# A change to a kernel

A Trainium2 kernel in raw Bass. Each change is traced through the code before it is run; then its result is given, and at the end why.

## The inputs

From the reference program:

~~~python
kernel_name = 'mk_metaformer_d1_conv_nhwc256_r2_0e5ce5'
~~~

The reference program's inputs, by name, type and shape:

~~~text
x: float32 [1, 192, 192, 128]
L0_conv_l_pair: float32 [1, 192, 192, 128]
L0_conv_protein_pair: float32 [1, 192, 192, 128]
L0_conv_inter_pair: float32 [1, 192, 192, 128]
L0_conv_z_mask: float32 [1, 192, 192]
L0_conv_ln_g: float32 [128]
L0_conv_ln_b: float32 [128]
L0_conv_lnc_g: float32 [64]
L0_conv_lnc_b: float32 [64]
L0_conv_Wg1: float32 [128, 64]
L0_conv_bg1: float32 [64]
L0_conv_Wg2: float32 [128, 64]
L0_conv_bg2: float32 [64]
L0_conv_Wg3: float32 [128, 64]
L0_conv_bg3: float32 [64]
L0_conv_W1: float32 [128, 64]
L0_conv_b1: float32 [64]
L0_conv_W2: float32 [128, 64]
L0_conv_b2: float32 [64]
L0_conv_W3: float32 [128, 64]
L0_conv_b3: float32 [64]
L0_conv_Wend: float32 [128, 128]
L0_conv_bend: float32 [128]
L0_conv_Wsum: float32 [64, 128]
L0_conv_bsum: float32 [128]
L0_ffn_Wr: float32 [128, 8]
L0_ffn_br: float32 [8]
L0_ffn_W1: float32 [8, 128, 256]
L0_ffn_b1: float32 [8, 256]
L0_ffn_W2: float32 [8, 256, 128]
L0_ffn_b2: float32 [8, 128]
L0_ffn_gamma: float32 [128]
L0_ffn_beta: float32 [128]
~~~

## The kernel

This version passes the check below. Parts that the changes do not touch are left out, as marked.

~~~python
from contextlib import ExitStack
import concourse.bass as bass
from concourse import mybir
F32 = mybir.dt.float32
F32R = mybir.dt.float32r
I32 = mybir.dt.int32
ALU = mybir.AluOpType
ACT = mybir.ActivationFunctionType
AX = mybir.AxisListType
P = 128
N = 192
CH = 128
HID = 64
BLOCK_A = 16
HALF_A = BLOCK_A // 2
NBLK = N // BLOCK_A
LOW = BLOCK_A
HIGH = HALF_A
TPB = LOW + HIGH
# ... lines 20 to 24 left out
FF = 256
# ... lines 26 to 38 left out
        self.eng, self.sem, self.count = eng, sem, 0
# ... lines 40 to 43 left out
def load_tiles(eng, dst, src, n, sem, tiles=(0, TPB)):
    lo, hi = tiles
    for t in range(lo, min(hi, LOW), HALF_A):
        eng.dma_start(dst[:, t:t + HALF_A, :],
                      src[bass.ds(BLOCK_A * n + t, HALF_A), 0:P, :].rearrange("a b c -> b a c")).then_inc(sem, 16)
# ... lines 49 to 57 left out
def ln_step(nc, dve, step, stepped, before, stats, work, channels, mulv, addv, rstd, shift, plus=0.0):
# ... lines 59 to 64 left out
        ins = v.tensor_tensor(work[:, 0:2, :].rearrange("p k w -> p w k"), stats[:, :, 1:3], stats[:, :, 4:6], ALU.add)
    elif step == 1:
        ins = v.tensor_tensor(diff, stats[:, :, 1], stats[:, :, 4], ALU.subtract)
    elif step == 2:
        ins = v.scalar_tensor_tensor(sq, diff, 0.25 * mulv, diff, ALU.mult, ALU.mult)
    elif step == 3:
        ins = v.scalar_tensor_tensor(var, m2, mulv / channels, sq, ALU.mult, ALU.add)
    elif step == 4:
        ins = v.tensor_scalar(var, var, addv, None, ALU.add)
    elif step == 5:
        ins = v.tensor_scalar(t.bitcast(I32), var.bitcast(I32), 1, None, ALU.arith_shift_right)
    elif step == 6:
        ins = v.tensor_scalar(y.bitcast(I32), t.bitcast(I32), -1.0, float(RSQRT_MAGIC), ALU.mult, ALU.add)
    elif step < 16:
        if step % 3 == 1:
            ins = v.tensor_tensor(t, y, y, ALU.mult)
        elif step % 3 == 2:
            ins = v.scalar_tensor_tensor(t, t, -0.5, var, ALU.mult, ALU.mult)
        else:
            ins = v.scalar_tensor_tensor(y, t, 1.5, y, ALU.add, ALU.mult)
    else:
        ins = v.scalar_tensor_tensor(shift, mean2, -0.5, y, ALU.mult, ALU.mult)
    ins.then_inc(stepped, 1)
def setup_parts(nc, d, s, ctx, ps):
    sb = lambda name, shape, dt=F32: ctx.enter_context(nc.sbuf_tensor(name, shape, dt))
    sem = lambda name: ctx.enter_context(nc.semaphore(name))
    zm_low = sb("zm_low", [P, N])
    zm_high = sb("zm_high", [64, N])
    ln_g, ln_b = sb("ln_g_col", [P, 1]), sb("ln_b_col", [P, 1])
    lnc_g, lnc_b = sb("lnc_g_col", [P, 1]), sb("lnc_b_col", [P, 1])
    fold = sb("fold", [P, P])
    foldc = sb("foldc", [HID, P])
    zeros = sb("zeros", [P, P])
    w_raw = sb("w_raw", [P, 512])
    ws_raw = sb("ws_raw", [P, CH])
# ... lines 100 to 120 stand in the diff
            sp.dma_start(dst, src).then_inc(loaded, 16)
    def scalar(act):
# ... lines 123 to 128 stand in the diff
                                base=0, pattern=[[-1, P]], channel_multiplier=1).then_inc(ident_made, 1)
        nc.gpsimd.memset(s["ones"][:], 1.0).then_inc(const_made, 1)
        nc.gpsimd.memset(zeros[:], 0.0).then_inc(const_made, 1)
        nc.gpsimd.memset(s["ws2"][:], 0.0).then_inc(const_made, 1)
# ... lines 133 to 138 stand in the diff
        chain.link(v.tensor_tensor(lnc_b[:], lnc_b[:], lnc_g[:], ALU.subtract))
        v.tensor_scalar(fold[:], zeros[:], ln_b[:, 0:1], 1.0 / CH, ALU.add, ALU.mult).then_inc(folds_made, 1)
        v.tensor_scalar(foldc[:], zeros[0:HID, :], lnc_b[0:HID, 0:1], 1.0 / HID, ALU.add, ALU.mult).then_inc(folds_made, 1)
        chain.link(v.tensor_scalar(bias_row[:, 0:512], bias_row[:, 0:512], 1.0 / CH, None, ALU.mult))
        v.tensor_scalar(bias_row[:, 512:640], bias_row[:, 512:640], 1.0 / HID, None, ALU.mult).then_inc(folds_made, 1)
        dve.wait_ge(folded, 1)
        v.scalar_tensor_tensor(s["w_all"][:], w_raw[:], ln_g[:, 0:1], ps[:, 0, :], ALU.mult, ALU.add)
        dve.wait_ge(folded, 2)
        for h in range(2):
            half = slice(HID * h, HID * h + HID)
            v.scalar_tensor_tensor(s["ws2"][half, CH * h:CH * h + CH], ws_raw[half, :], lnc_g[half, 0:1],
                                   ps[half, 1, 0:CH], ALU.mult, ALU.add)
        dve.wait_ge(zm_turned, 3)
        zt = s["mask"][:].rearrange("p (n u) -> p n u", u=TPB)
        v.tensor_copy(zt[:, :, 0:LOW], ps[:, 2, 0:N].rearrange("p (n u) -> p n u", u=BLOCK_A))
        for h in range(2):
            src = ps[64 * h:64 * h + 64, 3 + h, 0:N].rearrange("p (n u) -> p n u", u=BLOCK_A)
            ins = v.tensor_copy(zt[64 * h:64 * h + 64, :, LOW:TPB], src[:, :, HALF_A * h:HALF_A * h + HALF_A])
        ins.then_inc(mask_made, 1)
# ... lines 158 to 163 stand in the diff
            nc.tensor.transpose(ps[0:m, bank, 0:P], zm_low[:, cols], ident[:])
            nc.tensor.transpose(ps[0:m, bank, P:N], zm_high[:, cols], ident[0:64, 0:64]).then_inc(zm_turned, 1)
# ... lines 166 to 168 left out
        nc.tensor.matmul(ps[:, 1, 0:CH], foldc[:], ws_raw[0:HID, :], start=True, stop=False)
        nc.tensor.matmul(ps[:, 1, 0:CH], s["ones"][0:1, :], bias_row[:, 512:640], start=False, stop=True).then_inc(folded, 1)
    return sync, scalar, gpsimd, vector, tensor, mask_made
# ... lines 172 to 199 left out
    to = lambda name, rows=slice(0, P): bufs[name][rows].rearrange("p a c -> p (a c)")[:, cols]
# ... lines 201 to 205 left out
def project_phase(nc, d, s):
    with ExitStack() as ctx:
        sb = lambda name, shape, dt=F32: ctx.enter_context(nc.sbuf_tensor(name, shape, dt))
        sem = lambda name: ctx.enter_context(nc.semaphore(name))
# ... lines 210 to 218 left out
        q_out = sb("q_out", [P, TPB, HID])
        low_out = [sb("low_ab", [P, 2 * NCG, LOW, CC]), sb("low_pp", [P, NCG, LOW, CC]), sb("low_lp", [P, NCG, LOW, CC])]
        high_out = [sb("high_ab", [P, 2 * NCG, HIGH, CC]), sb("high_pp", [P, NCG, HIGH, CC]), sb("high_lp", [P, NCG, HIGH, CC])]
        psT = ctx.enter_context(nc.psum_tensor("psT_a", [P, 2, 512], F32))
        psZ = ctx.enter_context(nc.psum_tensor("psZ_a", [P, 3, 2, 512], F32))
        loaded = [sem(f"loaded_{name}") for name, _, _ in PASSES]
        statted, coefs_ready, own, pool_passed = sem("statted"), sem("coefs_ready"), sem("coef_stepped_a"), sem("pool_passed_a")
        q_made = sem("q_made")
# ... lines 227 to 233 stand in the diff
        srcs = [d[name] for name, _, _ in PASSES]
        def ahead(G, step, last):
# ... lines 236 to 244 left out
        def loops(eng, body):
            body(0, False)
            with eng.Fori(1, NBLK - 1) as n:
                body(n, False)
            body(NBLK - 1, True)
        @block.sync
        def _(sp):
            def load_operands(a_lo, a_hi, blocks):
                for i in range(3):
                    sp.wait_ge(stored[i], 48 * blocks)
                for dst, src in group_loads(s["operands"], d, 0, a_lo, a_hi):
                    sp.dma_start(dst, src).then_inc(s["operands_loaded"][0], 16)
# ... lines 257 to 260 left out
            def body(n, last):
                for i in range(len(PASSES)):
                    if not last:
                        sp.wait_ge(turned, NG_A * n + PASS_END[i])
                        load_tiles(sp, tiles_in[i], srcs[i], n + 1, loaded[i])
                    if i < 3:
                        sp.wait_ge(multiplied, NG_A * n + PASS_END[i])
                        dst = (d["s_ab"], d["s_pp"], d["s_lp"])[i]
                        sp.dma_start(dst[0:P, :, bass.ds(CC * BLOCK_A * n, CC * BLOCK_A)],
                                     low_out[i][:].rearrange("p g a c -> p g (a c)")).then_inc(stored[i], 16)
                        for h in range(2):
                            sp.dma_start(dst[P:N, :, bass.ds(CC * BLOCK_A * n + CC * HALF_A * h, CC * HALF_A)],
                                         high_out[i][64 * h:64 * h + 64].rearrange("p g a c -> p g (a c)")
                                         ).then_inc(stored[i], 16)
                    else:
                        if last:
                            load_operands(N - BLOCK_A, N, NBLK)
                        sp.wait_ge(q_made, QG * (n + 1))
                        sp.dma_start(d["s_q"][bass.ds(n, 1)].rearrange("o p c -> (o p) c"),
                                     q_out[:].rearrange("p t c -> p (t c)")).then_inc(stored[3], 16)
            body(0, False)
            with sp.Fori(1, NBLK - 1) as n:
# ... lines 283 to 291 stand in the diff
            count, (i, g, t0, size) = ahead(G, 3, last)
            if g == 0:
                wait(coefs_ready, len(PASSES) * (n + count // NG_A) + i + 1)
            for t in which(i, t0, size):
                ins = engine_op(tiles_in[i][:, t, :], coef[i][:, 0, t:t + 1], coef[i][:, 1, t:t + 1])
            ins.then_inc(sem_out, 1)
        @block.scalar
        def _(act):
            def op(x, r, b):
                return nc.scalar.activation(x, x, ACT.Identity, bias=b, scale=r)
            def copy_turned(n, count, grp):
                i, g, t0, size = grp
                act.wait_ge(turned, NG_A * n + count + 1)
                need(act, projected, NG_A * n + count - 1)
                nc.scalar.copy(xT[:, count % 2, 0:size * P], psT[:, count % 2, 0:size * P]).then_inc(copied, 1)
            def body(n, last):
                for G, (i, g, t0, size) in enumerate(GROUPS_A):
                    norm(act.wait_ge, op, normed_act, n, G, act_tiles, last)
# ... lines 310 to 322 left out
            for G in (-3, -2, -1):
                norm(act.wait_ge, op, normed_act, 0, G, act_tiles, False)
# ... lines 325 to 327 left out
        def _(pool):
# ... lines 329 to 332 left out
            def times_ab3(n, g):
# ... lines 334 to 337 left out
                nc.gpsimd.tensor_tensor(q_out[:, tiles, :], ip_prod[:, g % 4, :].rearrange("p (t c) -> p t c", t=4),
                                        ab3[:, tiles, :], ALU.mult).then_inc(q_made, 1)
            def body(n, last):
                for G, (i, g, t0, size) in enumerate(GROUPS_A):
                    norm(wait, op, normed_pool, n, G, pool_tiles, last)
                    if i == 0:
                        pool.wait_ge(gated, NG_A * n + G + 1)
                        gates = sig[:, G % 2, 0:size * 3 * HID].rearrange("p (t c) -> p t c", t=size)
                        zm = s["mask"][:, bass.ds(TPB * n + t0, size)].unsqueeze(2).broadcast_to([P, size, 3 * HID])
                        nc.gpsimd.tensor_tensor(gates, gates, zm, ALU.mult).then_inc(masked, 1)
# ... lines 348 to 352 left out
            for G in (-3, -2, -1):
                norm(wait, op, normed_pool, 0, G, pool_tiles, False)
            pool.wait_ge(mask_made, 1)
# ... lines 356 to 359 left out
        def _(pe):
# ... lines 361 to 364 left out
            def turn(n, count, grp):
# ... lines 366 to 371 left out
                ins.then_inc(turned, 1)
            def body(n, last):
                for G, (i, g, t0, size) in enumerate(GROUPS_A):
# ... lines 375 to 377 left out
                    pe.wait_ge(copied, NG_A * n + G + 1)
# ... lines 379 to 384 left out
            pe.wait_ge(mask_made, 1)
            loops(pe, body)
        @block.vector
        def _(dve):
# ... lines 389 to 398 left out
            def coef_step(n, i, step):
# ... lines 400 to 407 left out
                elif step == LN_STEPS:
                    dve.wait_ge(own, before + LN_STEPS)
                    v.tensor_scalar(coef[i][:, 1, :], coef[i][:, 1, :], 1.0, None, ALU.add).then_inc(own, 1)
# ... lines 411 to 414 left out
            def body(n, last):
                for G, (i, g, t0, size) in enumerate(GROUPS_A):
# ... lines 417 to 436 left out
                    if i == 0:
# ... lines 438 to 441 left out
                        v.tensor_tensor(ab3[:, t0:t0 + size, :], z[:, :, 2 * HID:3 * HID], gate[:, :, 2 * HID:3 * HID],
                                        ALU.mult).then_inc(multiplied, 1)
                    else:
                        z = psZ[:, G % 3, 0, :].rearrange("p (t c) -> p t c", t=size)[:, :, 0:HID]
                        gate = gate[:, 0:size * HID].rearrange("p (t c) -> p t c", t=size)
                        if i < 3:
                            v.tensor_tensor(out, z.rearrange("p t (g c) -> p t g c", c=CC),
                                            gate.rearrange("p t (g c) -> p t g c", c=CC), ALU.mult).then_inc(multiplied, 1)
                        else:
                            prod = ip_prod[:, g % 4, :].rearrange("p (t c) -> p t c", t=size)
                            v.tensor_tensor(prod, z, gate, ALU.mult).then_inc(multiplied, 1)
# ... lines 453 to 464 left out
def load_q(eng, d, s, n, k):
    lo, hi = CHUNKS[k]
    eng.dma_start(mix_buffers(s)[1][:, lo:hi, :].rearrange("p t c -> p (t c)"),
                  d["s_q"][bass.ds(n, 1), :, lo * HID:hi * HID].rearrange("o p c -> (o p) c")).then_inc(s["loaded_q"][k], 16)
def triangle_phase(nc, d, s):
    with ExitStack() as ctx:
        sb = lambda name, shape, dt=F32: ctx.enter_context(nc.sbuf_tensor(name, shape, dt))
        sem = lambda name: ctx.enter_context(nc.semaphore(name))
        sets = [s["operands"], {name: sb(name + "1", [P, N, CC]) for name in OPERANDS}]
        pp_low, ab1_low, ab1_high, ab2_low, lp_low, mov_high, sta_high = ([b[name] for b in sets] for name in OPERANDS)
        ab1T = sb("ab1T", [P, 2, N])
        psT = ctx.enter_context(nc.psum_tensor("psT_b", [P, 2, 512], F32))
        psO = ctx.enter_context(nc.psum_tensor("psO_b", [P, 4, 512], F32))
        loaded = s["operands_loaded"]
        turned, copied, summed, taken = sem("turned_b"), sem("copied_b"), sem("summed_b"), sem("taken_b")
        block = ctx.enter_context(nc.Block())
        def loops(eng, body):
            body(0, False)
            with eng.Fori(1, NCG // 2 - 1) as m:
                body(m, False)
            body(NCG // 2 - 1, True)
        @block.sync
        def _(sp):
            def body(m, last):
                for par in range(2):
                    g = 2 * m + par
                    need(sp, summed, CC * (g - 2) + CC if not isinstance(m, int) or m > 0 else 0)
                    if isinstance(m, int) and g == 0:
                        continue
                    for dst, src in group_loads(sets[par], d, g, 0, N):
# ... lines 495 to 500 stand in the diff
                for k, ch in enumerate(CHUNKS):
                    load_tiles(sp, mix_buffers(s)[0][:, p], d["x"], p, s["loaded_x"][p][k], ch)
        @block.tensor
        def _(pe):
            ident = s["ident"]
            def turn(m, par, c):
                C = CC * par + c
                if c == 0:
                    pe.wait_ge(loaded[par], 16 * N_LOADS * (m + 2 - par))
                need(pe, copied, 2 * CC * m + C - 1)
                lo, hi, t = ab1_low[par], ab1_high[par], psT[:, C % 2, :]
                nc.tensor.transpose(t[:, 0:P], lo[:, 0:P, c], ident[:])
                nc.tensor.transpose(t[:, P:N], hi[0:64, 0:P, c], ident[0:64, 0:64])
                nc.tensor.transpose(t[0:64, N:N + P], lo[:, P:N, c], ident[:])
                nc.tensor.transpose(t[0:64, N + P:2 * N], hi[0:64, P:N, c], ident[0:64, 0:64]).then_inc(turned, 1)
            def body(m, last):
                for C in range(2 * CC):
# ... lines 518 to 522 left out
                    pe.wait_ge(copied, 2 * CC * m + C + 1)
# ... lines 524 to 527 left out
                    for k, (sta, mov) in enumerate(steps):
                        nc.tensor.matmul(out[:, 0:N], sta[:, 0:P], mov, start=(k == 0), stop=(k == 2))
                    for h in range(2):
                        for k, (sta, mov) in enumerate(steps):
                            part = mov.rearrange("p (n u) -> p n u", u=BLOCK_A)[:, :, HALF_A * h:HALF_A * h + HALF_A]
                            ins = nc.tensor.matmul(out[64 * h:64 * h + 64, N:N + N // 2], sta[:, P:N], part,
# ... lines 534 to 538 left out
        def _(act):
            def body(m, last):
                for C in range(2 * CC):
                    par, c = divmod(C, CC)
                    act.wait_ge(turned, 2 * CC * m + C + 1)
                    need(act, summed, 2 * CC * m + C - 1)
                    nc.scalar.copy(ab1T[:, C % 2, :], psT[:, C % 2, 0:N])
                    nc.scalar.copy(sta_high[par][0:64, :, c], psT[0:64, C % 2, N:2 * N]).then_inc(copied, 1)
            loops(act, body)
        @block.vector
        def _(dve):
            tri = s["tri"][:].rearrange("p (n u) c -> p n u c", u=TPB)
            def body(m, last):
                for C in range(2 * CC):
                    dve.wait_ge(summed, 2 * CC * m + C + 1)
                    src = psO[:, C % 4, :]
                    at = bass.ds(2 * CC * m + C, 1)
                    nc.vector.tensor_copy(tri[:, :, 0:LOW, at].rearrange("p n u o -> p n (u o)"),
                                          src[:, 0:N].rearrange("p (n u) -> p n u", u=LOW))
                    nc.vector.tensor_copy(tri[:, :, LOW:TPB, at].rearrange("p n u o -> p n (u o)"),
                                          src[:, N:N + N // 2].rearrange("p (n u) -> p n u", u=HIGH)).then_inc(taken, 1)
# ... lines 560 to 563 left out
def mix_phase(nc, d, s):
    with ExitStack() as ctx:
        sb = lambda name, shape, dt=F32: ctx.enter_context(nc.sbuf_tensor(name, shape, dt))
        sem = lambda name: ctx.enter_context(nc.semaphore(name))
        x_in, q_in, xh = mix_buffers(s)
        x2 = sb("x2_c", [P, 2, TPB, CH])
        coef_x, coef_t = sb("coef_x_now", [P, 2, 2, TPB]), sb("coef_t", [P, 2, 2, TPB])
        coef_2 = sb("coef_2_now", [P, 2, 2, TPB])
# ... lines 572 to 580 left out
        stored = [chunk_sems(f"stored_x2{par}") for par in range(2)]
        coefx_ready, normed_act, normed_pool = sem("coefx_ready"), sem("normed_act_c"), sem("normed_pool_c")
        tri_normed, turned, copied, projected, gated, tri_projected = (
# ... lines 584 to 622 left out
        def _(sp):
# ... lines 624 to 626 left out
            def slot(m, par, j):
# ... lines 628 to 633 left out
                for k, (lo, hi) in enumerate(CHUNKS):
                    if j == hi // 2 - 1:
                        sp.wait_ge(x2_made, PAIRS * n + hi // 2)
                        sp.dma_start(d["s_x2"][bass.ds(n, 1), :, lo * CH:hi * CH].rearrange("o p c -> (o p) c"),
                                     x2[:, par, lo:hi, :].rearrange("p t c -> p (t c)")).then_inc(stored[par][k], 16)
# ... lines 639 to 641 left out
            for par in range(2):
                for k in range(len(CHUNKS)):
                    sp.wait_ge(stored[par][k], 16 * NBLK // 2)
        def norm_x(wait, op, sem_out, m, par, j, which):
# ... lines 646 to 651 left out
            if not isinstance(m, int) or PAIRS * n + j > 3:
                wait(turned, PAIRS * n + j - 3)
# ... lines 654 to 663 left out
        def _(act):
            def op(out, x, r, b):
                return nc.scalar.activation(out, x, ACT.Identity, bias=b, scale=r)
            def copy_turned(m, par, j):
                c = PAIRS * (2 * m + par) + j
                act.wait_ge(turned, c + 1)
                need(act, tri_projected, c - 1)
                nc.scalar.copy(xT[:, j % 2, :], psT[:, j % 2, 0:3 * P]).then_inc(copied, 1)
# ... lines 672 to 689 left out
        def _(pool):
# ... lines 691 to 694 left out
            def add_q(m, par, j):
# ... lines 696 to 699 left out
                nc.gpsimd.tensor_tensor(pair, pair, q_in[:, 2 * j:2 * j + 2, :], ALU.add).then_inc(added, 1)
            def slot(m, par, j):
# ... lines 702 to 713 left out
                nc.gpsimd.tensor_tensor(x2[:, par, 2 * j:2 * j + 2, :], y[:, j % 2], x_in[:, par, 2 * j:2 * j + 2, :],
                                        ALU.add).then_inc(x2_made, 1)
# ... lines 716 to 721 left out
        def _(pe):
            w_end = s["w_all"][:, 6 * HID:6 * HID + CH]
            def turn(m, par, j):
# ... lines 725 to 732 left out
                nc.tensor.transpose(psT[:, j % 2, 2 * P:3 * P], tri_n[:, j % 4].rearrange("p t c -> p (t c)"), s["ident"][:]
                                    ).then_inc(turned, 1)
            def slot(m, par, j):
                n = 2 * m + par
                c = PAIRS * n + j
                if there(m, par):
# ... lines 739 to 741 left out
                    pe.wait_ge(copied, c + 1)
# ... lines 743 to 765 left out
        def _(dve):
            v = nc.vector
            steps_t, steps_x = LN_STEPS + 2, LN_STEPS + 1
            def coef_x_of(m, par):
                n = 2 * m + par
                v.tensor_copy(coef_x[:, par], s["coef_x"][:, :, bass.ds(TPB * n, TPB)]).then_inc(coefx_ready, 1)
# ... lines 772 to 780 left out
            def coef_step_t(m, par, step):
# ... lines 782 to 788 left out
                elif step == LN_STEPS:
                    dve.wait_ge(stepped_t, before + LN_STEPS)
                    v.tensor_scalar(now[:, 1, :], now[:, 1, :], 1.0, None, ALU.add).then_inc(stepped_t, 1)
                else:
                    dve.wait_ge(stepped_t, before + LN_STEPS + 1)
                    zm = s["mask"][:, bass.ds(TPB * n, TPB)].unsqueeze(1).broadcast_to([P, 2, TPB])
                    v.tensor_tensor(now, now, zm, ALU.mult).then_inc(coefst_ready, 1)
# ... lines 796 to 802 left out
            def coef_step_x2(m, par, step):
# ... lines 804 to 810 left out
                else:
                    dve.wait_ge(stepped_x, before + LN_STEPS)
                    v.tensor_copy(s["coef_2"][:, :, bass.ds(TPB * n, TPB)], coef_2[:, par]).then_inc(coefs2_ready, 1)
            def slot(m, par, j):
# ... lines 815 to 819 left out
                for part in range(max(per_t, per_x)):
# ... lines 821 to 826 left out
                    if part == 1 and now:
# ... lines 828 to 833 left out
                        v.tensor_tensor(y[:, j % 2], psW[:, j % 2, 0:2 * CH].rearrange("p (t c) -> p t c", t=2),
                                        gate[:, j % 2], ALU.mult).then_inc(y_made, 1)
# ... lines 836 to 849 left out
                norm_tri(dve, op, tri_normed, 0, 0, j, 1)
            loops(dve, slot, ROUTE_FROM)
def load_x2(eng, d, s, n, k):
# ... lines 853 to 858 stand in the diff
        sem = lambda name: ctx.enter_context(nc.semaphore(name))
        E = EXPERTS
        wr, br = sb("wr", [CH, E]), sb("br", [1, E])
# ... lines 862 to 873 left out
        ps = ctx.enter_context(nc.psum_tensor("ps_route", [P, 4, 512], F32))
        loaded, below_made, own, own_a = sem("route_loaded"), sem("below_made"), sem("dve_own_r"), sem("act_exp")
        summed_shift, summed_all, mean_made, turned, mean_kept, logits = (
            sem(k) for k in ("summed_shift", "summed_all", "mean_made", "mean_turned", "mean_kept", "logits"))
        max_made, probs_ready, gap_made, chosen_made, experts_loaded = (
            sem(k) for k in ("max_made", "probs_ready", "gap_made", "chosen_made", "experts_loaded"))
# ... lines 880 to 885 stand in the diff
            nc.gpsimd.memset(below, 1.0).then_inc(below_made, 1)
            pool.wait_ge(below_made, 1)
            nc.gpsimd.affine_select(out=below, in_=below, compare_op=ALU.is_gt, fill=0.0, base=0,
                                    pattern=[[1, E], [-1, E]], channel_multiplier=0).then_inc(below_made, 1)
        @block.sync
        def _(sp):
            sp.dma_start(wr[:], d["Wr"]).then_inc(loaded, 16)
# ... lines 893 to 898 stand in the diff
                at = bass.ds(e, 1)
                half = slice(k * FF // P, (k + 1) * FF // P)
                sp.dma_start(s["w1"][:, k * FF:(k + 1) * FF], d["W1e"][at].rearrange("o c f -> (o c) f")).then_inc(experts_loaded, 16)
                sp.dma_start(w2_raw[:, half, :], d["W2e"][at].rearrange("o (c p) d -> p (o c) d", p=P)).then_inc(experts_loaded, 16)
# ... lines 903 to 908 stand in the diff
            psR = s["psR"][0:1, 0:CH]
            pe.wait_ge(summed_shift, 1)
            nc.tensor.matmul(psR, shift_sum[:], ones[:], start=False, stop=True).then_inc(summed_all, 1)
            pe.wait_ge(mean_made, 1)
            nc.tensor.matmul(ps[:, 0, 0:1], mean[:], ones[0:1, 0:1], start=True, stop=True).then_inc(turned, 1)
# ... lines 914 to 932 left out
        def _(dve):
# ... lines 934 to 936 left out
            v.reduce_sum(shift_sum[:], s["coef_2"][:, 1, :], AX.X).then_inc(summed_shift, 1)
            dve.wait_ge(summed_all, 1)
            v.tensor_scalar(mean[:], s["psR"][0:1, 0:CH], 1.0 / TOKENS, None, ALU.mult).then_inc(mean_made, 1)
            dve.wait_ge(turned, 1)
# ... lines 941 to 943 left out
            v.tensor_scalar(scal[:, 0:1], scal[:, 2:3], -1.0, None, ALU.mult).then_inc(max_made, 1)
# ... lines 945 to 949 left out
            v.tensor_scalar(scal[:, 3:4], scal[:, 2:3], -1.0, None, ALU.mult).then_inc(probs_ready, 1)
            by_f = vec[:, 2].unsqueeze(1).broadcast_to([1, E, E])
            by_e = vec[:, 2].unsqueeze(2).broadcast_to([1, E, E])
# ... lines 953 to 955 left out
            L(v.tensor_tensor(sq[:, 1], sq[:, 1], below, ALU.mult))
            L(v.tensor_tensor(sq[:, 0], sq[:, 0], sq[:, 1], ALU.add))
# ... lines 958 to 962 left out
            L(v.tensor_tensor(pick_v[:], pick[:], vec[:, 5].unsqueeze(1).broadcast_to([1, 2, E]), ALU.mult))
# ... lines 964 to 967 left out
            L(v.tensor_scalar(vec[:, 6], vec[:, 3], scal[:, 8:9], None, ALU.mult))
            L(v.tensor_tensor(pick_v[:], pick[:], vec[:, 6].unsqueeze(1).broadcast_to([1, 2, E]), ALU.mult))
            L(v.reduce_sum(val[:], pick_v[:], AX.X))
            v.tensor_tensor(scal[:, 5:6], val[:, 1:2], val[:, 0:1], ALU.subtract).then_inc(gap_made, 1)
            dve.wait_ge(own_a, 3)
# ... lines 973 to 978 stand in the diff
            L(v.tensor_scalar(b2_raw[:, 1, :], b2_raw[:, 1, :], w_col[0:1, 1:2], None, ALU.mult))
            v.scalar_tensor_tensor(b2_row[:], b2_raw[:, 0, :], w_col[0:1, 0:1], b2_raw[:, 1, :], ALU.mult, ALU.add).then_inc(b2_made, 1)
            for k in range(2):
                half = slice(k * FF // P, (k + 1) * FF // P)
                v.tensor_scalar(s["w2"][:, half, :], w2_raw[:, half, :], w_col[:, k:k + 1], None, ALU.mult)
# ... lines 984 to 990 left out
def ffn_phase(nc, d, s):
    with ExitStack() as ctx:
        sb = lambda name, shape, dt=F32: ctx.enter_context(nc.sbuf_tensor(name, shape, dt))
        sem = lambda name: ctx.enter_context(nc.semaphore(name))
# ... lines 995 to 1001 stand in the diff
        psT = ctx.enter_context(nc.psum_tensor("psT_d", [P, 2, 512], F32))
# ... lines 1003 to 1009 stand in the diff
        statted, stepped = sem("statted_d"), sem("coef_stepped_d")
        block = ctx.enter_context(nc.Block())
        NG = GROUPS_D
        def loops(eng, slot, tail=0):
# ... lines 1014 to 1016 left out
            with eng.Fori(2, NBLK - 1) as n:
                for g in range(NG):
                    slot(n, g, False)
            for g in range(NG):
                slot(NBLK - 1, g, True)
            for g in range(tail):
                slot(NBLK, g, True)
        def back(n, g, k):
            if g >= k:
                return (n, g - k) if not isinstance(n, int) or n < NBLK else None
            return None if isinstance(n, int) and n == 0 else (n - 1, g - k + NG)
        def following(n, g, last, k=1):
            if g + k < NG:
                return (n, g + k) if not isinstance(n, int) or n < NBLK else None
            return None if last else (n + 1, g + k - NG)
        @block.sync
        def _(sp):
            def store(m, k):
                lo, hi = CHUNKS[k]
                sp.wait_ge(final, NG * m + hi // 4)
                if hi <= LOW:
                    sp.dma_start(d["out"][bass.ds(BLOCK_A * m + lo, hi - lo), 0:P, :].rearrange("a b c -> b a c"),
                                 o_buf[:, lo:hi, :]).then_inc(stored[k], 16)
                else:
                    for h in range(2):
                        sp.dma_start(d["out"][bass.ds(BLOCK_A * m + HALF_A * h, HALF_A), P:N, :].rearrange("a b c -> b a c"),
                                     o_buf[64 * h:64 * h + 64, lo:hi, :]).then_inc(stored[k], 16)
            def slot(n, g, last):
# ... lines 1045 to 1050 left out
                if not last:
                    sp.wait_ge(normed, NG * n + g + 1)
# ... lines 1053 to 1057 left out
            for k in range(len(CHUNKS)):
                sp.wait_ge(stored[k], 16 * CHUNK_DMAS[k] * NBLK)
        @block.scalar
        def _(act):
            def copy_turned(n, g):
                act.wait_ge(turned, NG * n + g + 1)
                need(act, raised, NCHUNK * (NG * n + g - 1))
                nc.scalar.copy(xT_high[:, g % 2, :], psT[:, g % 2, :]).then_inc(copied, 1)
# ... lines 1066 to 1072 left out
            def slot(n, g, last):
                if not (isinstance(n, int) and n == NBLK):
                    for f in range(NCHUNK):
                        act.wait_ge(raised, NCHUNK * (NG * n + g) + f + 1)
                        if f == 0:
                            need(act, lowered, NG * n + g - 1)
                        nc.scalar.activation(hT[:, g % 2, f, :], psH[:, f, :], ACT.Gelu, bias=s["b1"][:, f:f + 1]).then_inc(gelued, 1)
# ... lines 1080 to 1087 left out
        def _(pe):
            def turn(n, g):
                pe.wait_ge(normed, NG * n + g + 1)
# ... lines 1091 to 1093 left out
                ins.then_inc(turned, 1)
            def slot(n, g, last):
                pe.wait_ge(copied, NG * n + g + 1)
                pe.wait_ge(split, NG * n + g + 1)
                for f in range(NCHUNK):
# ... lines 1099 to 1102 left out
                    nc.tensor.matmul(psH[:, f, :], low, xT_high[:, g % 2, :], start=False, stop=True).then_inc(raised, 1)
# ... lines 1104 to 1107 left out
                for i in range(4):
                    for f in range(NCHUNK):
                        if i == 0:
                            pe.wait_ge(gelued, NCHUNK * (NG * n + g) + f + 1)
                        ins = nc.tensor.matmul(psY[:, g % 2, i * CH:i * CH + CH], hT[:, g % 2, f, i * P:i * P + P],
                                               s["w2"][:, f, :], start=(f == 0), stop=(f == NCHUNK - 1))
                ins.then_inc(lowered, 1)
# ... lines 1115 to 1117 left out
        def _(pool):
            def spread(row):
                return row.unsqueeze(1).broadcast_to([P, 4, CH])
            def slot(n, g, last):
                four = back(n, g, 4)
                if four:
                    m, h = four
                    pool.wait_ge(u_made, NG * m + h + 1)
                    nc.gpsimd.tensor_tensor(u[:, h % 2], u[:, h % 2], spread(s["gamma"][:]), ALU.mult).then_inc(scaled, 1)
                if not (isinstance(n, int) and n == NBLK):
                    k = CHUNK_OF[4 * g]
                    pool.wait_ge(normed, NG * n + g + 1)
                    need(pool, v_made, NG * n + g - 1)
                    nc.gpsimd.tensor_tensor(xb[:, g % 2], xh[:, g % 2], spread(s["b2"][:]), ALU.add).then_inc(xb_made, 1)
# ... lines 1132 to 1134 left out
                    nc.gpsimd.tensor_tensor(x2b[:, 4 * g:4 * g + 4, :], x2[:, 4 * g:4 * g + 4, :], spread(s["beta"][:]),
                                            ALU.add).then_inc(x2b_made, 1)
            loops(pool, slot, 4)
        @block.vector
        def _(dve):
            v = nc.vector
            def norm(n, g, i):
                t = 4 * g + i
                if i == 0:
                    k = CHUNK_OF[t]
                    if t == CHUNKS[k][0]:
# ... lines 1146 to 1155 stand in the diff
                v.tensor_tensor(xT_low[:, g % 2, :], psT[:, g % 2, :], xT_high[:, g % 2, :].bitcast(F32), ALU.subtract
                                ).then_inc(split, 1)
# ... lines 1158 to 1170 left out
            def finish(n, g):
                k = CHUNK_OF[4 * g]
                dve.wait_ge(scaled, NG * n + g + 1)
                if 4 * g == CHUNKS[k][0]:
                    need(dve, stored[k], 16 * CHUNK_DMAS[k] * n)
                tiles = slice(4 * g, 4 * g + 4)
                v.tensor_tensor(o_buf[:, tiles, :], u[:, g % 2], x2b[:, tiles, :], ALU.add).then_inc(final, 1)
            def slot(n, g, last):
                one, two, four = (back(n, g, k) for k in (1, 2, 4))
                nxt, nxt2 = following(n, g, last), following(n, g, last, 2)
                for step in range(LN_STEPS):
                    if two:
                        coef_step(*two, step)
                    if step < 4 and nxt2:
                        norm(*nxt2, step)
# ... lines 1186 to 1191 left out
                if not (isinstance(n, int) and n == NBLK):
                    dve.wait_ge(lowered, NG * n + g + 1)
# ... lines 1194 to 1202 stand in the diff
                      Wg3, bg3, W1, b1, W2, b2, W3, b3, Wend, bend, Wsum, bsum, Wr, br, W1e, b1e, W2e, b2e, gamma, beta, out):
    grid = lambda ap: ap.rearrange("o a b c -> (o a) b c")
    d = dict(x=grid(x), lp=grid(l_pair), pp=grid(protein_pair), ip=grid(inter_pair), zm=z_mask.rearrange("o a b -> (o a) b"),
             ln_g=ln_g, ln_b=ln_b, lnc_g=lnc_g, lnc_b=lnc_b, Wg1=Wg1, bg1=bg1, Wg2=Wg2, bg2=bg2, Wg3=Wg3, bg3=bg3,
             W1=W1, b1=b1, W2=W2, b2=b2, W3=W3, b3=b3, Wend=Wend, bend=bend, Wsum=Wsum, bsum=bsum,
             Wr=Wr, br=br, W1e=W1e, b1e=b1e, W2e=W2e, b2e=b2e, gamma=gamma, beta=beta, out=grid(out))
    scratch = lambda name, shape: nc.dram_tensor(name, shape, F32, kind="Internal").ap()
    d["s_ab"] = scratch("scratch_ab", (N, 2 * NCG, N * CC))
    d["s_pp"] = scratch("scratch_pp", (N, NCG, N * CC))
    d["s_lp"] = scratch("scratch_lp", (N, NCG, N * CC))
    d["s_q"] = scratch("scratch_q", (NBLK, P, TPB * HID))
    d["s_x2"] = scratch("scratch_x2", (NBLK, P, TPB * CH))
    with ExitStack() as ctx:
        s = {}
        for name, shape in (("ident", [P, P]), ("ones", [P, P]), ("w_all", [P, 6 * HID + CH]), ("ws2", [P, 2 * CH]),
                            ("mask", [P, NBLK * TPB]), ("coef_x", [P, 2, NBLK * TPB]), ("coef_2", [P, 2, NBLK * TPB]),
                            ("w1", [P, 2 * FF]), ("w2", [P, NCHUNK, CH]), ("b1", [P, NCHUNK]), ("b2", [P, CH]),
                            ("gamma", [P, CH]), ("beta", [P, CH])):
            s[name] = ctx.enter_context(nc.sbuf_tensor(name, shape, F32))
        for name in ("w1_high", "w1_low"):
# ... lines 1223 to 1228 stand in the diff
        s["shared"] = ctx.enter_context(nc.sbuf_tensor("shared", [P, len(OPERANDS), N, CC], F32))
        s["operands"] = {name: s["shared"][:, k] for k, name in enumerate(OPERANDS)}
        project_phase(nc, d, s)
        with nc.sbuf_tensor("tri", [P, NBLK * TPB, HID], F32) as tri:
# ... lines 1233 to 1239 left out
_CONV = ['l_pair', 'protein_pair', 'inter_pair', 'z_mask', 'ln_g', 'ln_b', 'lnc_g', 'lnc_b', 'Wg1', 'bg1', 'Wg2', 'bg2',
         'Wg3', 'bg3', 'W1', 'b1', 'W2', 'b2', 'W3', 'b3', 'Wend', 'bend', 'Wsum', 'bsum']
_FFN = ['Wr', 'br', 'W1', 'b1', 'W2', 'b2', 'gamma', 'beta']
# ... lines 1243 to 1258 left out
~~~

## The check

Each version is built for the chip and then run in the instruction-level simulator with its race detector on. The run must end, and the outputs must be finite and agree with the reference within bounds. A version can fail by a data race, a semaphore race, a deadlock, NaN or inf, wrong values, a read of memory that it has not written, or a refusal by the build. The simulator fills memory that was never written with NaN and refuses most reads of bytes that still belong to an earlier tile.

## Change 1, to the kernel above

~~~diff
--- before.py
+++ after.py
@@ -100,21 +100,20 @@
     bias_row = sb("bias_row", [1, 640])
     loaded, ident_made, const_made = sem("setup_loaded"), sem("ident_made"), sem("const_made")
     folds_made, folded, zm_turned, own = sem("folds_made"), sem("folded"), sem("zm_turned"), sem("setup_own")
-    mask_made = sem("mask_made")
+    more_loaded, mask_made = sem("setup_more_loaded"), sem("mask_made")
     gate_order = ((0, "W1", "b1"), (64, "W2", "b2"), (128, "W3", "b3"),
                   (192, "Wg1", "bg1"), (256, "Wg2", "bg2"), (320, "Wg3", "bg3"))
     row = lambda ap: ap.rearrange("(o c) -> o c", o=1)
     col = lambda ap: ap.rearrange("(c o) -> c o", o=1)
-    loads = [(zm_low[:], d["zm"][0:P, :]), (zm_high[:], d["zm"][P:N, :]),
-             (ln_g[:], col(d["ln_g"])), (ln_b[:], col(d["ln_b"])),
+    loads = [(ln_g[:], col(d["ln_g"])), (ln_b[:], col(d["ln_b"])),
              (w_raw[:, 384:512], d["Wend"]), (bias_row[:, 384:512], row(d["bend"])),
              (bias_row[:, 512:640], row(d["bsum"]))]
     for off, w, b in gate_order:
         loads += [(w_raw[:, off:off + HID], d[w]), (bias_row[:, off:off + HID], row(d[b]))]
+    more_loads = [(zm_low[:], d["zm"][0:P, :]), (zm_high[:], d["zm"][P:N, :])]
     for h in range(2):
         half = slice(HID * h, HID * h + HID)
-        loads += [(lnc_g[half, :], col(d["lnc_g"])), (lnc_b[half, :], col(d["lnc_b"])), (ws_raw[half, :], d["Wsum"])]
-    loads += [(s[k][:], row(d[k]).broadcast_to([P, CH])) for k in ("gamma", "beta")]
+        more_loads += [(lnc_g[half, :], col(d["lnc_g"])), (lnc_b[half, :], col(d["lnc_b"])), (ws_raw[half, :], d["Wsum"])]
     n_loads = len(loads)
     def sync(sp):
         for dst, src in loads[0::2]:
@@ -123,6 +122,8 @@
         for dst, src in loads[1::2]:
             act.dma_start(dst, src).then_inc(loaded, 16)
     def gpsimd(pool):
+        for dst, src in more_loads:
+            pool.dma_start(dst, src).then_inc(more_loaded, 16)
         nc.gpsimd.memset(s["ident"][:], 0.0).then_inc(ident_made, 1)
         pool.wait_ge(ident_made, 1)
         nc.gpsimd.affine_select(out=s["ident"][:], in_=s["ident"][:], compare_op=ALU.not_equal, fill=1.0,
@@ -133,6 +134,7 @@
     def vector(dve):
         dve.wait_ge(const_made, 3)
         dve.wait_ge(loaded, 16 * n_loads)
+        dve.wait_ge(more_loaded, 16 * len(more_loads))
         chain = Chain(dve, own)
         v = nc.vector
         chain.link(v.tensor_tensor(ln_b[:], ln_b[:], ln_g[:], ALU.subtract))
@@ -158,6 +160,7 @@
     def tensor(pe):
         pe.wait_ge(ident_made, 2)
         pe.wait_ge(loaded, 16 * n_loads)
+        pe.wait_ge(more_loaded, 16 * len(more_loads))
         ident = s["ident"]
         for bank, cols in ((2, slice(0, P)), (3, slice(P, N)), (4, slice(64, N))):
             m = cols.stop - cols.start
@@ -227,7 +230,7 @@
         normed_act, normed_pool = sem("normed_act"), sem("normed_pool")
         turned, copied, projected = sem("turned"), sem("copied"), sem("projected")
         gated, masked, multiplied = sem("gated"), sem("masked"), sem("multiplied")
-        stored = [sem("stored_ab"), sem("stored_pp"), sem("stored_lp"), sem("stored_q")]
+        stored = [sem("stored_ab"), sem("stored_pp"), sem("stored_lp"), s["stored_q"]]
         setup = setup_parts(nc, d, s, ctx, psZ[:].rearrange("p a b c -> p (a b) c"))
         setup_sync, setup_scalar, setup_gpsimd, setup_vector, setup_tensor, mask_made = setup
         block = ctx.enter_context(nc.Block())
@@ -283,9 +286,6 @@
                 body(n, False)
             load_operands(0, N - BLOCK_A, NBLK - 1)
             body(NBLK - 1, True)
-            for i in range(3):
-                sp.wait_ge(stored[i], 48 * NBLK)
-            sp.wait_ge(stored[3], 16 * NBLK)
         def norm(wait, engine_op, sem_out, n, G, which, last):
             if ahead(G, 3, last) is None:
                 return
@@ -495,6 +495,7 @@
                         sp.dma_start(dst, src).then_inc(loaded[par], 16)
             loops(sp, body)
             sp.wait_ge(summed, CC * (NCG - 1))
+            sp.wait_ge(s["stored_q"], 16 * NBLK)
             for k in range(len(CHUNKS)):
                 load_q(sp, d, s, 0, k)
             for p in range(2):
@@ -853,6 +854,12 @@
     lo, hi = CHUNKS[k]
     eng.dma_start(s["x2"][:, lo:hi, :].rearrange("p t c -> p (t c)"),
                   d["s_x2"][bass.ds(n, 1), :, lo * CH:hi * CH].rearrange("o p c -> (o p) c")).then_inc(s["x2_loaded"][k], 16)
+def norm_x2(nc, s, n, g, i):
+    t = 4 * g + i
+    r, b = (s["coef_2"][:, q, bass.ds(TPB * n + t, 1)] for q in range(2))
+    ins = nc.vector.tensor_scalar(s["xh_d"][:, g % 2, i, :], s["x2"][:, t, :], r, b, ALU.mult, ALU.add)
+    if i == 3:
+        ins.then_inc(s["normed_d"], 1)
 def route_phase(nc, d, s):
     with ExitStack() as ctx:
         sb = lambda name, shape, dt=F32: ctx.enter_context(nc.sbuf_tensor(name, shape, dt))
@@ -880,6 +887,7 @@
         weights_made, weights_spread, b1_turned, b2_made, b2_spread = (
             sem(k) for k in ("weights_made", "weights_spread", "b1_turned", "b2_made", "b2_spread"))
         block = ctx.enter_context(nc.Block())
+        affine_loaded = sem("affine_loaded")
         below = sq[:, 2]
         @block.gpsimd
         def _(pool):
@@ -893,6 +901,8 @@
             sp.dma_start(br[:], d["br"].rearrange("(o e) -> o e", o=1)).then_inc(loaded, 16)
             for k in range(len(CHUNKS)):
                 load_x2(sp, d, s, 0, k)
+            for k in ("gamma", "beta"):
+                sp.dma_start(s[k][:], d[k].rearrange("(o c) -> o c", o=1).broadcast_to([P, CH])).then_inc(affine_loaded, 16)
             sp.wait_ge(chosen_made, 1)
             for k in range(2):
                 e = sp.value_load(chosen[0:1, k:k + 1], min_val=0, max_val=E - 1)
@@ -903,6 +913,7 @@
                 sp.dma_start(b1_rows[half, :], d["b1e"][at].rearrange("o (c p) -> (o c) p", p=P)).then_inc(experts_loaded, 16)
                 sp.dma_start(b2_raw[0:1, k, :], d["b2e"][at]).then_inc(experts_loaded, 16)
             sp.wait_ge(experts_loaded, 8 * 16)
+            sp.wait_ge(affine_loaded, 2 * 16)
         @block.tensor
         def _(pe):
             ones = s["ones"]
@@ -973,6 +984,10 @@
             L(v.tensor_scalar(scal[:, 9:10], scal[:, 6:7], 1.0, None, ALU.add))
             L(v.reciprocal(w_pair[:, 0:1], scal[:, 9:10]))
             v.tensor_tensor(w_pair[:, 1:2], scal[:, 6:7], w_pair[:, 0:1], ALU.mult).then_inc(weights_made, 1)
+            dve.wait_ge(s["x2_loaded"][0], 16)
+            for g in range(2):
+                for k in range(4):
+                    norm_x2(nc, s, 0, g, k)
             dve.wait_ge(weights_spread, 1)
             L(v.tensor_copy(w_col[:], ps[:, 2, 0:2]))
             dve.wait_ge(experts_loaded, 8 * 16)
@@ -995,7 +1010,7 @@
         G4 = 4 * CH
         x2 = s["x2"]
         x2b, vv, o_buf = sb("x2_beta", [P, TPB, CH]), sb("ffn_sum", [P, TPB, CH]), sb("out_buf", [P, TPB, CH])
-        xh, xb, u = sb("xh_d", [P, 2, 4, CH]), sb("xh_b2", [P, 2, 4, CH]), sb("u_d", [P, 2, 4, CH])
+        xh, xb, u = s["xh_d"], sb("xh_b2", [P, 2, 4, CH]), sb("u_d", [P, 2, 4, CH])
         xT_high, xT_low = sb("xT_high", [P, 2, G4], F32R), sb("xT_low", [P, 2, G4], F32R)
         hT = sb("hT", [P, 2, NCHUNK, G4])
         stats, work, coef = sb("stats_d", [P, 2, 4, 6]), sb("work_d", [P, 6, 4]), sb("coef_d", [P, 2, 2, 4])
@@ -1003,7 +1018,8 @@
         psH = ctx.enter_context(nc.psum_tensor("psH_d", [P, NCHUNK, 512], F32))
         psY = ctx.enter_context(nc.psum_tensor("psY_d", [P, 2, 512], F32))
         loaded, stored = s["x2_loaded"], [sem(f"stored_out_{i}") for i in range(len(CHUNKS))]
-        normed, turned, copied, raised, gelued, lowered = (sem(f"{k}_d") for k in ("normed", "turned", "copied", "raised", "gelued", "lowered"))
+        normed = s["normed_d"]
+        turned, copied, raised, gelued, lowered = (sem(f"{k}_d") for k in ("turned", "copied", "raised", "gelued", "lowered"))
         xb_made, x2b_made, v_made, u_made, scaled, final = (
             sem(k) for k in ("xb_made", "x2b_made", "v_made", "u_made", "scaled", "final"))
         split = sem("split_d")
@@ -1146,10 +1162,7 @@
                         dve.wait_ge(loaded[k], 16 * (n + 1))
                     need(dve, turned, NG * n + g - 1)
                     need(dve, xb_made, NG * n + g - 1)
-                r, b = (s["coef_2"][:, q, bass.ds(TPB * n + t, 1)] for q in range(2))
-                ins = v.tensor_scalar(xh[:, g % 2, i, :], x2[:, t, :], r, b, ALU.mult, ALU.add)
-                if i == 3:
-                    ins.then_inc(normed, 1)
+                norm_x2(nc, s, n, g, i)
             def split_low(n, g):
                 dve.wait_ge(copied, NG * n + g + 1)
                 need(dve, raised, NCHUNK * (NG * n + g - 1))
@@ -1194,9 +1207,6 @@
                     dve.wait_ge(xb_made, NG * n + g + 1)
                     v.tensor_tensor(vv[:, 4 * g:4 * g + 4, :], psY[:, g % 2, :].rearrange("p (t c) -> p t c", t=4), xb[:, g % 2],
                                     ALU.add).then_inc(v_made, 1)
-            for g in range(2):
-                for i in range(4):
-                    norm(0, g, i)
             split_low(0, 0)
             loops(dve, slot, 4)
 def metaformer_kernel(nc, x, l_pair, protein_pair, inter_pair, z_mask, ln_g, ln_b, lnc_g, lnc_b, Wg1, bg1, Wg2, bg2,
@@ -1223,6 +1233,8 @@
             s[name] = ctx.enter_context(nc.sbuf_tensor(name, [P, 2 * FF], F32R))
         s["x2"] = ctx.enter_context(nc.sbuf_tensor("x2_d", [P, TPB, CH], F32))
         s["x2_loaded"] = [ctx.enter_context(nc.semaphore(f"loaded_d_{k}")) for k in range(len(CHUNKS))]
+        s["stored_q"], s["normed_d"] = (ctx.enter_context(nc.semaphore(k)) for k in ("stored_q", "normed_d"))
+        s["xh_d"] = ctx.enter_context(nc.sbuf_tensor("xh_d", [P, 2, 4, CH], F32))
         chunk_sems = lambda name: [ctx.enter_context(nc.semaphore(f"{name}_{k}")) for k in range(len(CHUNKS))]
         s["loaded_q"], s["loaded_x"] = chunk_sems("loaded_qc"), [chunk_sems(f"loaded_xc{par}") for par in range(2)]
         s["operands_loaded"] = [ctx.enter_context(nc.semaphore(f"loaded_{k}")) for k in ("even", "odd")]
~~~

### Trace

1. The hunks, in order.
 - Setup loads: `zm_low`, `zm_high`, `lnc_g`, `lnc_b`, `ws_raw` move to `more_loads` and the new `more_loaded`. The `gamma`/`beta` loads leave setup.
 - Setup `gpsimd`: issues `more_loads` before its memsets.
 - Setup `vector` and `tensor`: each gains a wait on `more_loaded`.
 - Project: `stored[3]` becomes the outer `s["stored_q"]`.
 - Project `sync`: the closing waits, `48 * NBLK` three times and `16 * NBLK` once, are deleted.
 - Triangle `sync`: waits `s["stored_q"]` at `16 * NBLK` before `load_q`.
 - New function `norm_x2`, writing `s["xh_d"]` and incrementing `s["normed_d"]`.
 - Route: `affine_loaded`, two loads of `gamma`/`beta`, one wait on SP, and one wait and eight `norm_x2` calls on DVE.
 - FFN: `xh` and `normed` come from `s`; `norm` calls `norm_x2`; the two prologue groups go.
 - Top level: two semaphores and `xh_d` ([P, 2, 4, CH], 4096 B per partition).

2. Setup counts. `loads` has 5 + 12 = 17 entries, split between SP and ACT, and `n_loads` follows `len(loads)`. `more_loads` has 2 + 2*3 = 8, so the target is 128. Each is a plain F32 copy issued from Pool, with neither cast nor transpose. The PE transposes of `zm_low` and `zm_high` and the matmul on `ws_raw[0:HID, :]` come after `pe.wait_ge(more_loaded, 16 * len(more_loads))`. The DVE use of `lnc_g` and `lnc_b` comes after the same wait on `dve`. All 8 must land, so completion order does not matter. Closed.

3. `gamma` and `beta`. Does anything read them before route? The printed readers are Pool's `spread(s["gamma"][:])` and `spread(s["beta"][:])` in the FFN. Route's SP stream ends with `sp.wait_ge(affine_loaded, 2 * 16)`, before the FFN block. Closed for the printed readers. `affine_loaded` is entered after `block`, so the ExitStack leaves it before the block. What leaving a semaphore emits is not printed, so no finding rests on it.

4. `norm_x2` in route. `dve.wait_ge(s["x2_loaded"][0], 16)` covers chunk 0. `load_tiles` steps by HALF_A = 8 tiles, which suggests a first chunk of at least 8, although the `CHUNKS` line is left out. Groups 0 and 1 use tiles 0 to 7, and the old prologue also waited for 16 at n = 0. `coef_2` is already read in route by `v.reduce_sum(shift_sum[:], s["coef_2"][:, 1, :], AX.X)`. `xh_d` is now alive throughout, so no other buffer takes its bytes between route and FFN.

5. `normed_d` counts. Route raises it to 2 (i == 3 for g = 0 and 1). In the FFN, slot (0, 0) does group 2 through `following(n, g, last, 2)`, giving 3. PE's first turn needs 1, and `split_low(0, 0)` needs `copied` 1, which comes from that turn. The last trip has `nxt2` None once g + 2 passes NG, giving NG * NBLK altogether as before. The deleted prologue had no `need` that applied at n = 0. No deadlock.

6. Are the `stored[0..2]` waits still covered? In the last body, at i == 3, SP runs `load_operands(N - BLOCK_A, N, NBLK)`, which begins with `sp.wait_ge(stored[i], 48 * blocks)` for three i, with blocks = 12: 576 each. All stores of ab, pp and lp are issued at i = 0, 1, 2, before that. So `low_out` and `high_out` have been read in full, and the DRAM scratch for the triangle is complete. Those three deletions are redundant.

7. And the q store? After `load_operands`, the last body issues `sp.wait_ge(q_made, QG * (n + 1))` and the store from `q_out[:]` that increments `stored[3]`. This is the last DMA of SP in project, and `load_operands` did not wait for it. The wait for 16 * 12 = 192 formerly followed at once. Now it stands in triangle after `loops(sp, body)` and `sp.wait_ge(summed, CC * (NCG - 1))`. For the DRAM side that is enough: `load_q` reads `s_q` after it.

8. What about the SBUF side? `q_out` is made by `sb("q_out", [P, TPB, HID])` inside project's ExitStack, so its 24 * 64 * 4 = 6144 B per partition are released when `project_phase` returns. The next allocation is `nc.sbuf_tensor("tri", [P, NBLK * TPB, HID], F32)`, 288 * 64 * 4 = 73728 B, and then `sets[1]`, seven tensors of `[P, N, CC]`. Does either cover `q_out`?

9. Sizes. The buffer behind `mix_buffers` holds x_in, 2 * 24 * 128 * 4 = 24576 B, and q_in, 6144 B. If, as the name and use suggest, it is `shared`, then 7 * 192 * CC * 4 >= 30720 gives CC = 8 for a power of two, and `shared` and `sets[1]` are 43008 B each. The released region from its start is then covered for 73728 + 43008 = 116736 B. The persistent tensors named in the code come to about 79000 B.

10. The position of `q_out` depends on lines 210 to 218, which are left out, but it is bounded. After it come `low_out` and `high_out` (24576 B) and setup's tensors (about 8200 B). The Trainium skill's SBUF page gives about 208 KiB usable per partition, 212992 B. So `q_out` ends at most near 212992 - 79000 - 32800 = 101200 B above the region's start. With released space handed out again from the same start, that lies inside `tri` or `sets[1]`. `tiles_in`, four buffers of 24 * 128 * 4 B, would put it near the boundary of the two.

11. Who writes there first? In triangle, m = 0, par = 0 does `continue`; par = 1 calls `need(sp, summed, ... 0)`, which asks for nothing yet, and issues `group_loads(sets[par], d, g, 0, N)` into `sets[1]` at once. DVE writes `tri[:, :, 0:LOW, at]` after `summed` reaches 1, and each column C spreads over the whole tensor, so the first trip already reaches every token's row. `summed` 1 rests on PE, ACT and `loaded[0]`, raised by the operand loads. None of them waits for the q store.

12. Does sharing SP's queue, or the end of the block, order the store? The Trainium skill's DMA page says two DMAs on one queue or engine are not ordered, and that only the full completion increment tells that the data has moved. A block end that brings engines together sees the DMA issued, not complete. No printed wait on `stored_q` precedes either writer. The only one stands after SP's triangle loop, and neither DVE's first copies nor the first par = 1 load waits behind it. The suspicion stands: the last q store's read of `q_out` is unordered with writes into reused bytes.

13. The remaining place is space. `xh_d` adds 4096 B to the phases other than FFN. Triangle totals about 79000 + 116736 + ab1T 1536 = 197300 B, some 15 KB under the limit. Project and mix cannot be totalled.

14. Weighing. Setup, route and FFN changes close on their waits. The deleted `sp.wait_ge(stored[3], 16 * NBLK)` also guarded the release of `q_out`, and its replacement guards only DRAM. This is met at the start of triangle, on any schedule for a detector that works from ordering, before any output. The remaining doubt is the unseen placement of buffers. The forecast is a data race on the former bytes of `q_out`.

Verdict before the run: it fails with a data race (chance of passing: 17 in 100).

### Result

The version failed with a data race.

~~~text
RaceCondition: Single-core race (core 0)
WRITE(tri) without proper synchronization with prior op READ(q_out) that updates stored_q to 192, but this WRITE only waited on stored_q >= 176. The prior op is SDMA packets on HWDGE queue of SP (qSPDynamicHW) engines 0,1,2,3,4,5,6,7,8,9,10,11,12,13,14,15 (#336 on engine 0).
Prior Instruction I-245 :  SP DMACopy wait:S[q_made]>=72 out=[dt.float32@scratch_q_set+2162688:[[1536, 128], [1, 1536]]] in=[dt.float32@q_out_set:[[1536, 128], [1, 1536]]] queue=qSPDynamicHW mode=Copy oob_is_err=True cce_op=AluOpType.bypass single_packet=False ant_dge_precooked=True  update:S[stored_q]+=16
Current Instruction I-5104 : DVE TensorCopy wait:S[summed_b]>=1 out=[dt.float32@tri_set:[[18432, 128], [1536, 12], [64, 16]]] in=[dt.float32@psO_b_set:[[2048, 128], [1, 192]]] 
~~~

## Why change 1 failed

Another version passed the same check. Against the failing version:

~~~diff
--- before.py
+++ after.py
@@ -485,6 +485,7 @@
             body(NCG // 2 - 1, True)
         @block.sync
         def _(sp):
+            sp.wait_ge(s["stored_q"], 16 * NBLK)
             def body(m, last):
                 for par in range(2):
                     g = 2 * m + par
@@ -495,7 +496,6 @@
                         sp.dma_start(dst, src).then_inc(loaded[par], 16)
             loops(sp, body)
             sp.wait_ge(summed, CC * (NCG - 1))
-            sp.wait_ge(s["stored_q"], 16 * NBLK)
             for k in range(len(CHUNKS)):
                 load_q(sp, d, s, 0, k)
             for p in range(2):
@@ -549,6 +549,7 @@
         @block.vector
         def _(dve):
             tri = s["tri"][:].rearrange("p (n u) c -> p n u c", u=TPB)
+            dve.wait_ge(s["stored_q"], 16 * NBLK)
             def body(m, last):
                 for C in range(2 * CC):
                     dve.wait_ge(summed, 2 * CC * m + C + 1)
~~~

The deleted `sp.wait_ge(stored[3], 16 * NBLK)` was the last thing holding SP in the project phase until the final q store had read `q_out`. In the last trip `load_operands(N - BLOCK_A, N, NBLK)` waits only `stored[0..2]`; the store of `q_out` is issued after it and raises `stored_q` from 176 to 192.

`q_out` is allocated in `project_phase`'s own ExitStack, so its bytes are free afterwards and `tri` is allocated over them. The moved wait for 192 stands in triangle's SP stream after `loops(sp, body)`. DVE's first `tensor_copy` into `tri` (I-5104) waits only `summed_b` >= 1, which does not depend on that store. The message says the write had waited only for `stored_q` >= 176, while I-245 brings 192.

In the repair, `dve.wait_ge(s["stored_q"], 16 * NBLK)` before DVE's loop removes the reported pair, and SP's wait moved before its loop orders SP's loads into `sets[1]` as well. Both are real ordering, so the fault is cured, not silenced.

The rule comes from the DMA skill page: a DMA is known to have finished only at its full semaphore count. On a chip the store could therefore pick up triangle data in place of q, since nothing orders the two; the long work before the first copy makes that unlikely in time (not run).

The trace in hindsight. The forecast was right. Steps 7, 8 and 12 decided it: the q store is issued after `load_operands`, `q_out` is released, and no printed wait precedes DVE's first copies. The result settles the placement doubt: `tri` overlaps `q_out`. Steps 9 and 10 rested on left-out allocations and a guessed CC. The message's `q_out` row stride of 1536 elements agrees with 6144 B, and the `tri` stride of 18432 with 73728 B. Step 11's other writer, SP's first load into `sets[1]`, is not named by the message; the passing version puts SP's wait before its loop, so it is ordered there. Step 9 leaves out `xh`, the third buffer that `mix_buffers` returns, so its 30720 B is only a lower bound; the finding does not rest on it.

To carry over. When a wait on a store's completion moves into a later phase, check both sides of the store: the DRAM reader and every first writer, on each engine, into the SBUF bytes that its released source buffer gives up.
